# A change to a kernel

A Trainium2 kernel in raw Bass. Each change is traced through the code before it is run; then its result is given, and at the end why.

## The inputs

From the reference program:

~~~python
kernel_name = 'mk_macaron_d1_jaxref_r8_7b21a2'
_drawn_inputs = setup_inputs
def setup_inputs(seed: int=0):
    np.random.seed(seed)
    _w = jnp.asarray
    def _L0_attn_setup():
        import jax, jax.numpy as jnp
        import numpy as np
        HIDDEN = 256
        N_HEADS = 16
        N_KV_HEADS = 4
        HEAD_DIM = 128
        THETA = 10000.0
        MASK_NEG = -2.3819763e+38
        def apply_rotary_emb(x, theta=THETA):
            B, S, H, D = x.shape
            half = D // 2
            freqs = 1.0 / theta ** (jnp.arange(0, D, 2, dtype=jnp.float32) / D)
            ang = jnp.arange(S, dtype=jnp.float32)[:, None] * freqs[None, :]
            cos = jnp.cos(ang)[None, :, None, :]
            sin = jnp.sin(ang)[None, :, None, :]
            xf = x.astype(jnp.float32)
            x1, x2 = (xf[..., :half], xf[..., half:])
            real = x1 * cos - x2 * sin
            imag = x1 * sin + x2 * cos
            return jnp.concatenate([real, imag], axis=-1).astype(x.dtype)
        key = jax.random.key(seed)
        k1, k2, k3 = jax.random.split(key, 3)
        B, S = (2, 256)
        lim_qkv = 1.0 / np.sqrt(HIDDEN)
        lim_o = 1.0 / np.sqrt(N_HEADS * HEAD_DIM)
        x = jax.random.normal(k1, (B, S, HIDDEN), dtype=jnp.float32)
        Wqkv = jax.random.uniform(k2, (HIDDEN, (N_HEADS + 2 * N_KV_HEADS) * HEAD_DIM), minval=-lim_qkv, maxval=lim_qkv, dtype=jnp.float32)
        Wo = jax.random.uniform(k3, (N_HEADS * HEAD_DIM, HIDDEN), minval=-lim_o, maxval=lim_o, dtype=jnp.float32)
        return {'x': x, 'Wqkv': Wqkv, 'Wo': Wo}
    _L0_attn_in = _L0_attn_setup()
    def _L0_ffn_setup():
        import jax, jax.numpy as jnp
        import numpy as np
        B, T, D, F, E, K = (2, 128, 256, 96, 16, 2)
        key = jax.random.key(seed)
        k0, k1, k2, k3, k4 = jax.random.split(key, 5)
        scale = 0.02
        return {'x': jax.random.normal(k0, (B, T, D), dtype=jnp.float32), 'router_w': jax.random.normal(k1, (D, E), dtype=jnp.float32) * scale, 'gate_w': jax.random.normal(k2, (E, D, F), dtype=jnp.float32) * scale, 'up_w': jax.random.normal(k3, (E, D, F), dtype=jnp.float32) * scale, 'down_w': jax.random.normal(k4, (E, F, D), dtype=jnp.float32) * scale}
    _L0_ffn_in = _L0_ffn_setup()
    _d = {'L0_attn_x': _L0_attn_in['x'], 'L0_attn_Wqkv': _L0_attn_in['Wqkv'], 'L0_attn_Wo': _L0_attn_in['Wo'], 'L0_ffn_router_w': _L0_ffn_in['router_w'], 'L0_ffn_gate_w': _L0_ffn_in['gate_w'], 'L0_ffn_up_w': _L0_ffn_in['up_w'], 'L0_ffn_down_w': _L0_ffn_in['down_w']}
    _x0 = _d['L0_attn_x']
    _d['L0_attn_x'] = jax.random.normal(jax.random.fold_in(jax.random.key(seed), 1), (4, 512, 256), dtype=_x0.dtype)
    del _x0
    return _d
def setup_inputs(seed=0):
    import zlib
    import numpy as np
    out = dict(_drawn_inputs(seed))
    spreads = {}
    factors = {'L0_ffn_router_w': 8.0,
     'L0_ffn_gate_w': 7.789,
     'L0_ffn_up_w': 7.719,
     'L0_ffn_down_w': 7.69}
    for name, (base, spread) in spreads.items():
        noise = np.random.default_rng([zlib.crc32(name.encode()), seed]).standard_normal(out[name].shape)
        drawn = base * np.exp(spread * noise) if base else spread * noise
        out[name] = jnp.asarray(drawn.astype(out[name].dtype))
    for name, factor in factors.items():
        out[name] = (out[name] * factor).astype(out[name].dtype)
    return out
~~~

## The kernel

This version passes the check below. Parts that the changes do not touch are left out, as marked.

~~~python
from contextlib import ExitStack
import concourse.bass as bass
import numpy as np
from concourse import mybir
F32 = mybir.dt.float32
F32R = mybir.dt.float32r
BF16 = mybir.dt.bfloat16
I32 = mybir.dt.int32
ALU = mybir.AluOpType
ACT = mybir.ActivationFunctionType
AX_X = mybir.AxisListType.X
P = 128
EPS = 1e-5
class Pool:
    def __init__(self, z, p, n, b0, b1, tiles, halves):
        self.p, self.n, self.b0, self.b1, self.tiles, self.halves = p, n, b0, b1, tiles, halves
        self.nt = (b1 - b0) * z.T
        self.t0 = b0 * z.T
        self.nh = self.nt // 2
        self.pairs = 2 * self.nt * P
        self.tokens = n * z.N + self.t0
        self.ns = z.E - 1 + -(-(2 * self.nt * P - (z.E - 1)) // P)
        self.end = tiles + self.ns
class Sizes:
    def __init__(self, x, wqkv, wo, router, gate):
        self.B, self.S, self.D = x
        self.E, _, self.F = gate
        self.T = self.S // P
# ... lines 29 to 40 left out
def program(nc, A, z, ctx):
    B, S, D, E, F, T, K, G, KV, N = z.B, z.S, z.D, z.E, z.F, z.T, z.K, z.G, z.KV, z.N
    pools = []
    for n, b0, b1 in ((0, 0, 1), (0, 1, B), (1, 0, B - 1), (1, B - 1, B)):
        before = pools[-1] if pools else None
        pools.append(Pool(z, len(pools), n, b0, b1, before.end if before else 0,
                          before.halves + before.nh if before else 0))
    MT = max(q.nt for q in pools)
# ... lines 49 to 56 left out
    def routing(at, name):
        nt = MT if name == "C" else N
        return {
            "L": sb("L" + name, [P, MT * E], F32, at),
            "cf": sb("cf" + name, [P, K * E + E + 1], F32, at),
            "stats": sb("fstats" + name, [P, nt, 6], F32, at),
            "mv": sb("fmv" + name, [P, 5, nt], F32, at),
            "rs": sb("frs" + name, [P, 4, nt], F32, at),
# ... lines 65 to 78 left out
    with ExitStack() as own:
        sb("wF_below", [P, 40, 512], F32, own)
        lxC = sb("lxC", [P, 1, 512], F32, own)
        C = routing(own, "C")
# ... lines 83 to 87 left out
    xf = sb("xf", [P, K, S], F32)
# ... lines 89 to 107 left out
    prob1 = sb("prob1", [P, G, S], F32)
    prob0 = sb("prob0", [P, G, S - P], F32)
    prob = [prob0, prob1]
    ropeB = sb("ropeB", [P, 2, S], F32)
    cos = sb("cos", [P, S], F32)
    sin = sb("sin", [P, S], F32)
# ... lines 114 to 187 left out
    pt_hi = sem("pt_hi")
    pt_lo = sem("pt_lo")
    pv_done = sem("pv_done")
    a_hi = sem("a_hi")
    a_lo = sem("a_lo")
    wo_done = sem("wo_done")
    xadd_done = sem("xadd_done")
    UB = KV * T
    PB = KV * T * (T + 1) // 2
    SBANK, TBANK, OBANK, WBANK, JBANK = 0, 3, 5, 6, 7
    LAST_TILES = 2, 3, 1, 0
    def tile_of(b, k):
        return LAST_TILES[k % T] if b == B - 1 and LAST_GROUP <= k < UB else k % T
    def tiles_before(k, b=0):
        g, i = divmod(k, T)
        return g * T * (T + 1) // 2 + sum(tile_of(b, g * T + u) + 1 for u in range(i))
    def bank_of(m):
        return SBANK + (1 if m == UB * G - 1 else m % 3)
    def bank_before(m):
        M = UB * G
        return next(d for d in range(1, 9) if bank_of((m - d) % M) == bank_of(m % M))
    KCOL, VCOL, VALUES = G, G + 1, G + 2
    LAST_GROUP = UB - T
    LN_GROUP = KV - 2
    ORDER = {
        "pe": """
        S,0,0 S,0,1 T,-1,0 V,-2,2 W,-3,1 T,-1,1 J,0,4 S,0,2 V,-1,0 T,-1,2 S,0,3 V,-1,1 W,-2,0 T,-1,3 S,1,0 S,1,1
        V,-1,2 J,0,0 W,-2,1 V,-1,3 T,0,0 S,1,2 S,1,3 S,2,0 J,0,1 W,-1,0 V,0,0 T,1,0 S,2,1 S,2,2 W,-1,1 J,0,2
        T,1,1 S,2,3 V,1,0 W,0,0 S,3,0 J,0,3 W,0,1 T,2,0 V,1,1 S,3,1 J,0,5 T,2,1 S,3,2 V,2,0 J,0,6 S,3,3 T,2,2
        W,1,0 V,2,1""",
        "act": """
        pt_hi,-1,0 exp,0,0 exp,0,1 a_hi,-2,0 pt_hi,-1,1 Ja,0,4 pt_hi,-1,2 exp,0,2 exp,0,3 pt_hi,-1,3 exp,1,0
        rope_hi,0,4 exp,1,1 Ja,0,0 a_hi,-1,0 pt_hi,0,0 exp,1,2 exp,1,3 rope_hi,0,0 exp,2,0 Ja,0,1 pt_hi,1,0
        exp,2,1 a_hi,0,0 exp,2,2 pt_hi,1,1 rope_hi,0,1 Ja,0,2 exp,2,3 exp,3,0 Ja,0,3 rope_hi,0,2 pt_hi,2,0
        a_hi,1,0 exp,3,1 Ja,0,5 pt_hi,2,1 exp,3,2 Ja,0,6 rope_hi,0,3 pt_hi,2,2 exp,3,3""",
        "dve": """
        pt_lo,-2,2 x_add2,-3,0 max,0,0 recip,-1,0 max,0,1 pt_lo,-1,0 x_add,-3,1 a_lo,-2,0 x_add2,-3,1 pt_lo,-1,1
        Jd,0,4 max,0,2 max,0,3 pt_lo,-1,2 x_add,-2,0 max,1,0 x_add2,-2,0 pt_lo,-1,3 recip,0,0 max,1,1 Jd,0,0
        x_add,-2,1 x_add2,-2,1 max,1,2 a_lo,-1,0 pt_lo,0,0 max,1,3 max,2,0 Jd,0,1 x_add,-1,0 recip,1,0
        x_add2,-1,0 max,2,1 max,2,2 pt_lo,1,0 x_add,-1,1 a_lo,0,0 x_add2,-1,1 Jd,0,2 max,2,3 pt_lo,1,1 x_add,0,0
        x_add2,0,0 max,3,0 recip,2,0 Jd,0,3 x_add,0,1 x_add2,0,1 max,3,1 pt_lo,2,0 a_lo,1,0 max,3,2 pt_lo,2,1
        max,3,3 Jd,0,6 x_add,1,0""",
        "pool": """
        PM,0,4 PL,0,4 PM,0,0 PL,0,0 PM,0,1 PL,0,1 PM,0,2 PL,0,2 PM,0,3 PL,0,3""",
    }
    ORDER_LAST = {
        "pe": """
        S,0,0 S,0,1 T,-1,0 V,-2,2 W,-3,1 T,-1,1 S,0,2 T,-1,2 S,0,3 V,-1,0 W,-2,0 V,-1,1 T,-1,3 S,1,0 V,-1,2 W,-2,1
        T,0,0 S,1,1 V,-1,3 T,0,1 S,1,2 V,0,0 W,-1,0 T,0,2 S,1,3 V,0,1 W,-1,1 S,2,0 V,0,2 T,1,0 S,2,1 T,1,1 S,2,2
        V,1,0 W,0,0 T,1,2 S,2,3 V,1,1 W,0,1 T,1,3 S,3,0 V,1,2 S,3,1 T,2,0 V,1,3 S,3,2 T,2,1 S,3,3 V,2,0 W,1,0
        V,2,1 T,3,0 W,1,1 V,3,0 W,2,0 W,2,1""",
        "act": """
        pt_hi,-1,0 exp,0,0 exp,0,1 a_hi,-2,0 pt_hi,-1,1 pt_hi,-1,2 exp,0,2 exp,0,3 pt_hi,-1,3 pt_hi,0,0 exp,1,0
        a_hi,-1,0 pt_hi,0,1 exp,1,1 pt_hi,0,2 exp,1,2 exp,1,3 a_hi,0,0 pt_hi,1,0 exp,2,0 pt_hi,1,1 exp,2,1 exp,2,2
        pt_hi,1,2 exp,2,3 pt_hi,1,3 exp,3,0 pt_hi,2,0 exp,3,1 a_hi,1,0 pt_hi,2,1 exp,3,2 exp,3,3 pt_hi,3,0 a_hi,2,0
        a_hi,3,0""",
        "dve": """
        pt_lo,-2,2 x_add2,-3,0 max,0,0 recip,-1,0 max,0,1 pt_lo,-1,0 x_add,-3,1 a_lo,-2,0 x_add2,-3,1 pt_lo,-1,1
        max,0,2 pt_lo,-1,2 max,0,3 x_add,-2,0 x_add2,-2,0 pt_lo,-1,3 recip,0,0 max,1,0 pt_lo,0,0 x_add,-2,1
        x_add2,-2,1 max,1,1 a_lo,-1,0 pt_lo,0,1 max,1,2 x_add,-1,0 x_add2,-1,0 pt_lo,0,2 max,1,3 x_add,-1,1
        max,2,0 x_add2,-1,1 recip,1,0 a_lo,0,0 pt_lo,1,0 max,2,1 pt_lo,1,1 max,2,2 x_add,0,0 x_add2,0,0 max,2,3
        pt_lo,1,2 x_add,0,1 max,3,0 x_add2,0,1 recip,2,0 pt_lo,1,3 max,3,1 pt_lo,2,0 a_lo,1,0 max,3,2 pt_lo,2,1
        max,3,3 x_add,1,0 x_add2,1,0 recip,3,0 pt_lo,3,0 a_lo,2,0 x_add,1,1 x_add2,1,1 x_add,2,0 x_add2,2,0
        a_lo,3,0 x_add,2,1 x_add2,2,1""",
        "pool": "",
    }
    def group_order(engine, g, table=None, first=False):
        out, due = [], carried.get((engine, g - 1), [])
        for item in (table or ORDER)[engine].split():
            what, unit, n = item.split(",")
            k, n = int(unit) + g * T, int(n)
            out.append((what, k, n))
            due = [(wait - 1, w) for wait, w in due]
            if what == "recip":
                out += [("ln", k, step) for step in (LN_FIRST if first else LN_AT).get(k, ())]
            if g == LN_GROUP and what in ("J", "Ja", "Jd") and n == VALUES:
                due = [(after, (what, k, -1 - kk)) for kk, after in enumerate(AX_AFTER[what])]
            out += [w for wait, w in due if wait == 0]
            due = [(wait, w) for wait, w in due if wait > 0]
        carried[engine, g] = due
# ... lines 268 to 274 stand in the diff
    JB = JN, (G + 1) * KV, JN - KV
    FIRST = [KCOL, *range(G), VCOL, VALUES]
    def task_count(k, col):
        more, k = divmod(k, UB)
        n = order.index((k, col))
        ropes = sum(0 <= c < VCOL for _, c in order[:n])
        dv = sum(c != VCOL for _, c in order[:n])
        return G + 3 + more * JB[0] + n, G + 1 + more * JB[1] + ropes, G + 2 + more * JB[2] + dv
    def first_counts(r):
        return [r, min(r, G + 1), min(r, G + 1)]
    def counts_of(b, k, col, counts):
        return counts or [JB[i] * b + v for i, v in enumerate(task_count(k, col))]
    def values_use(g):
        if g == 0:
            return G + 2
        n = next(n for n, (k, c) in enumerate(order) if c == VALUES and k // T == g - 1)
        return G + 2 + sum(c != VCOL for _, c in order[:n + 1])
    def wo_bank(b, k, half):
        return OBANK if half == 1 and k == UB - 1 and b == B - 1 else WBANK
    def bank_of_task(k, c):
        return JBANK if k >= 0 or c[0] % 2 == 0 else OBANK
    def rope_slot(col):
        return FIRST.index(col) % 2
    def slot_left(col):
        return 0 if col == KCOL else 1
    def projected(g):
        return G + 3 + JN * (B - 1) + sum(n >= 0 and k < g * T for k, n in order)
    PT_SLOT, A_SLOT, ODD, EVEN, XH = 0, 8, 12, 24, 36
    def set_base(g):
        return EVEN if g % 2 == 0 else ODD
    def q_at(g, h, part):
        return wF[:, set_base(g) + 2 * h + part]
    def k_at(g, part):
        return wF[:, set_base(g) + 2 * G + part]
    def first_q(g, h):
        return wF_raw[:, set_base(g) + 2 * h, 0:P]
    def first_k(g):
        return wF_raw[:, set_base(g) + 1, 0:P]
    def v_at(g, part):
        return wF[:, set_base(g) + 2 * G + 2 + part]
    def pT_at(n, part):
        return wF[:, PT_SLOT + 2 * (n % 4) + part]
    def a_at(k, part):
        return wF[:, A_SLOT + 2 * (k % 2) + part]
    def xh_at(kk):
        return wF[:, XH + kk]
    def xl_at(kk):
        return wF[:, XH + K + kk]
    def qkv_w(g, col, k, part):
        at = (col % 2) * D + k * P
        return wA[:, 2 * (3 * g + col // 2) + part, at:at + P]
    def wo_w(g, h, part):
        hq = G * g + h
        at = (hq % 2) * D
        return wA[:, 2 * (z.UQ + hq // 2) + part, at:at + D]
    SCALE = float(P) ** -0.5
    HP = P // 2
    wF_flat = wF_raw[:].rearrange("p a c -> p (a c)")
    wA_flat = wA_raw[:].rearrange("p a c -> p (a c)")
    GU_AT, DN_AT = (0, 12 * 512), (12 * 512, EVEN * 512)
    def gu_w(n, at, width):
        return (wF_flat, wA_flat)[n][:, bass.ds(at + GU_AT[n], width)]
    def dn_w(n, at, width):
        return wF_flat[0:F, bass.ds(at + DN_AT[n], width)]
    def tile_at(q, s):
        r = s % XR
        if r >= 7:
            return work[:, (r - 7) * RW:(r - 6) * RW]
        flat, base = ((wF_flat, 20 * 512), (wA_flat, 27 * 512))[q.n]
        return flat[:, base + r * RW:base + (r + 1) * RW]
    def rows_of(q):
        if q.p == 2:
            return rowC[:]
        flat, at = (wF_flat, 24 * 512 + q.t0 * RW) if q.n == 0 else (wA_flat, 24 * 512)
        return flat[:, at:at + q.nt * RW].rearrange("p (j c) -> p j c", c=RW)
    def row(q, j):
        return rows_of(q)[:, j, 0:D]
    def a0_row(t):
        return xf[:].rearrange("p k s -> p (k s)")[:, t * D:(t + 1) * D]
    def zeros():
        return wA_flat[:, 24 * 512:24 * 512 + RW]
    ROUTE = [O, O, C, O]
    def plane(q, i):
        flat = ROUTE[q.p]["L"][:] if i == 0 else ROUTE[q.p]["lg"][:, i - 1]
        return flat[:, span(q)[0] * E:span(q)[1] * E].rearrange("p (t e) -> p t e", e=E)
    def per_token(q, name, i):
        return ROUTE[q.p][name][:, i, span(q)[0]:span(q)[1]]
    chosen = {}
    FIRST_HALVES = 4
    def span(q):
        return chosen.get(q.p, (0, q.nt))
    def row_weights(q):
        return rows_of(q)[:, :, D:D + 1].rearrange("p j o -> p (j o)")
    def gap(q, i):
        return per_token(q, "lm", (5 if q.p == 0 else 3) + i)
    def onehot(q, i):
        return ROUTE[q.p]["mb"][:, i, 0:q.nt * E]
    def router_w(q, k):
        return ROUTE[q.p]["cf"][:, k * E:(k + 1) * E]
    def falling(q):
        return ROUTE[q.p]["cf"][:, K * E:(K + 1) * E]
    def slot_index(q):
        return ROUTE[q.p]["cf"][:, (K + 1) * E:(K + 1) * E + 1]
    def upper(q):
        return ROUTE[q.p]["cb"][:, 0:P]
    def ones(q):
        return ROUTE[q.p]["cb"][:, P:2 * P]
    def resets(q):
        at = 2 * P if q.nt == MT else 2 * P + MT * E
        return ROUTE[q.p]["cb"][:, at:at + q.nt * E]
    def lx(q, h):
        return lxC[:, 0] if q.p == 2 else wF_raw[:, 34 + (q.halves + h) % 2]
    XBANKS, GUBANKS, HBANK, YBANK, LXBANKS, A0BANKS = (0, 1), (3, 4), 2, 6, (7, 6), (JBANK, OBANK)
    LOGBANKS = (2, 5, None, 5)
    def rank_bank(q):
        return third_bank(RANKS) if q.p == 2 else LOGBANKS[q.p]
    def lx_bank(q, h):
        return LXBANKS[(q.halves + h) % 2] if q.n == 0 else third_bank(h) if q.p == 2 else JBANK
    def logits_at(q, h, halves=1):
        if q.p == 2:
            return ps[:, third_bank(h), 0:2 * E]
        bank = GUBANKS[1] if q.p == 1 and h < FIRST_HALVES else LOGBANKS[q.p]
        return ps[:, bank, 2 * h * E:2 * (h + halves) * E]
    def ranks_at(q):
        return ps[:, rank_bank(q), MT * E:MT * E + q.nt * E]
    def counts_at(q):
        return ps[:, rank_bank(q), 2 * MT * E:2 * MT * E + E]
    def copies(q, h):
        return (1, 2 + (h >= FIRST_HALVES), 4 + h, 4 + pools[2].nh)[q.p]
    def x_at(s):
        return ps[:, XBANKS[s % 2], 0:K * P]
    def gu_ps(s):
        return ps[:, GUBANKS[s % 2]]
    def h_at(s):
        return ps[0:F, HBANK, 0:P]
    def y_at(s):
        return ps[:, YBANK, 0:D]
    def unit(u):
        return wA[:, 2 * u], wA[:, 2 * u + 1], wA_raw[:, 2 * u + 1]
    GU_PARTS, DN_PARTS = 4, 2
    W_LANDED = 16 * (GU_PARTS + DN_PARTS)
    def head_of(engine):
        return [(w, k, n) for w, k, n in group_order(engine, 0) if k >= 0]
    def spread(items, extra, start=0.0, end=1.0):
        items = list(items)
        L = len(items)
        at = [int(L * (start + (end - start) * j / max(len(extra), 1))) for j in range(len(extra))]
        for j, (a, e) in enumerate(zip(at, extra)):
# ... lines 423 to 435 stand in the diff
                items = spread(items, [("power", 0, (5, 7)[b - 1])], 0.65, 0.7)
            if g == 3 and b > 0 and engine == "dve":
                items = spread(spread(items, [("early", b - 1, n) for n in range(4)], 0.05, 0.55),
                               [("early", b - 1, n) for n in (4, 5)], 0.85, 0.9)
            if (b, g) in GATHERS and engine == "pool":
                items = spread(items, [("gather", 0, j) for j in GATHERS[b, g]], 0.0, 0.5 if g == 1 else 1.0)
            if (b, g) == (0, 1) and engine in ("act", "dve"):
# ... lines 443 to 470 stand in the diff
        return TBANK + (tiles_before(g * T + i) + j + 1) % 2
    def third_tile(h):
        g, i, j = LOGIT_AFTER[h]
        return (B - 1) * PB + tiles_before(g * T + i) + j
    def third_pool(engine, g, items):
        due = [(int(len(items) * (start + (end - start) * j / len(steps))), n)
               for start, end, steps in SHARES[engine].get(g, []) for j, n in enumerate(steps)]
        out, after = [], AFTER[engine].get(g, {})
        for at, (what, k, n) in enumerate(items):
            out += [("third", 0, step) for place, step in due if place == at]
            out.append((what, k, n))
            step = after.get(f"{what},{k - (g or KV) * T},{n}")
            if step is not None:
                out.append(("third", 0, step))
        return out + [("third", 0, step) for place, step in due if place >= len(items)]
    def tail_of(engine):
        out = []
# ... lines 488 to 495 stand in the diff
        first, second = pools[2 * n:2 * n + 2]
        for i in range(-2, first.ns + second.ns + 2):
            q, at = (first, i) if i < first.ns else (second, i - first.ns)
            yield q, at, first.tiles + i
    def has_tile(n, at):
        return pools[2 * n].tiles <= at < pools[2 * n + 1].end
    def pool_of(at):
        return next(q for q in pools if at < q.end)
    def yo(s):
        at = 36 * 512 + (s % RING) * D
        return wA_flat[:, at:at + D]
    def loaded(s):
        return 16 * (s // XR + 1)
    def stored(s):
        return 16 * (s // RING + 1)
    def last_in(r, end):
        return max(s for s in range(end) if s % RING == r)
    LOAD_FROM, SPLIT_FROM, LATE = 1, 9, z.UA - 2
    def split_at(at):
        u, odd = divmod(at - SPLIT_FROM, 2)
        return u if odd == 0 and 0 <= u < LATE else None
    def load_at(at):
        u, odd = divmod(at - LOAD_FROM, 2)
        return u if odd == 0 and 0 <= u < LATE else None
    def pair(n, j):
        if n == 1:
            return divmod(j, 2)
        b, r = divmod(j, 2 * T)
        k, t = divmod(r, T)
        return b * T + t, k
    def gathers_of(q):
        return range(2 * q.t0, 2 * (q.t0 + q.nt))
    def accumulated(k):
        return 16 * (k + 1)
    ADD_FROM = 7
    def gathered(j):
        return wF_flat[:, (j % GR) * D:(j % GR + 1) * D]
    NORMS = [O["rs"][:, :, pools[p].t0:pools[p].t0 + pools[p].nt] for p in (0, 1)] + [rs[:]] * (2 * B - 2)
    NORMS += [C["rs"][:, :, 0:T], O["rs"][:, :, 0:T]]
    NORMS = list(enumerate(NORMS))
    chain = {"n": 0, "norms": 0}
    block = ctx.enter_context(nc.Block())
    def gate_up_weights(engine, n):
        width = E * z.GU // GU_PARTS
        for i in range(GU_PARTS):
            engine.dma_start((wF_flat, wA_flat)[n][:, GU_AT[n] + i * width:GU_AT[n] + (i + 1) * width],
                             A["wgu"][:, i * width:(i + 1) * width]).then_inc(w_in[n], 16)
    def down_weights(engine, n):
        width = E * D // DN_PARTS
        for i in range(DN_PARTS):
            engine.dma_start(wF_flat[0:F, DN_AT[n] + i * width:DN_AT[n] + (i + 1) * width],
                             A["wdn"][:, i * width:(i + 1) * width]).then_inc(w_in[n], 16)
    @block.sync
    def _(sp):
        def router_constants(q):
            sp.dma_start(ROUTE[q.p]["cf"][:], A["cf"]).then_inc(cf_in, 16)
        def rank_constants(q):
            sp.dma_start(ROUTE[q.p]["cb"][:], A["cb"]).then_inc(cb_in, 16)
        def zero_rows(n):
            end = pools[n].pairs
            sp.dma_start(xs[n][end:end + P, :], zeros()).then_inc(zero_out[n], 16)
        def load_tile(q, s):
            at = q.tiles + s
            if s == 0:
                sp.wait_ge(begin_done, q.p + 1)
            first = nc.values_load(begin[s:s + 1, q.p:q.p + 1], engines=[mybir.EngineType.SP], min_val=0, max_val=q.pairs,
                                   skip_runtime_bounds_check_because="the table holds the least of that and a place")
            if s == 0:
                sp.wait_ge(scattered[q.p], 16 * q.nt)
                if q.n == 0:
                    sp.wait_ge(zero_out[q.p], 16)
            if at >= XR:
                sp.wait_ge(y_evac, at - XR + 1)
            sp.dma_start(tile_at(q, at), xs[q.p][bass.ds(first, P), :]).then_inc(xg_in[at % XR], 16)
        def store_tile(q, s):
            at = q.tiles + s
            sp.wait_ge(y_evac, at + 1)
            sp.dma_start(ys[q.p][s * P:(s + 1) * P, :], yo(at)).then_inc(y_out[at % RING], 16)
        def tiles(first, second, then=lambda: None):
            loads = [(first, s) for s in range(first.ns)] + [(second, s) for s in range(second.ns)]
# ... lines 576 to 627 left out
    def _(act):
# ... lines 629 to 733 left out
        def rope_hi(b, k, col, counts=None):
# ... lines 735 to 740 left out
            first, dst, part = (first_k(g), k_at(g, 0), slice(0, S)) if col == KCOL else \
                               (first_q(g, col), q_at(g, col, 0), slice(P, S))
# ... lines 743 to 752 left out
        def pt_his(b, k, j):
# ... lines 754 to 758 left out
            nc.scalar.activation(pT_at(tb, 0), ps[:, TBANK + tb % 2], ACT.Copy).then_inc(pt_hi, 1)
        def a_his(b, k):
# ... lines 761 to 763 left out
            nc.scalar.activation(a_at(k, 0), ps[:, OBANK], ACT.Copy).then_inc(a_hi, 1)
        def do(b, items):
            for what, k, n in items:
                if what == "exp":
                    exp(b, k, n)
                elif what == "pt_hi":
                    pt_his(b, k, n)
                elif what == "a_hi":
# ... lines 772 to 796 left out
        for h in range(1, pools[1].nh):
            lx_copy(pools[1], h)
            for j in range(2 * h + 4, min(2 * h + 6, pools[1].nt)):
# ... lines 800 to 808 left out
    def _(dve):
# ... lines 810 to 877 left out
        def route(q, part):
            if part == 0:
                dve.wait_ge(lcopy_done, copies(q, span(q)[1] // 2 - 1))
                dve.wait_ge(cf_in, 16 * (1 if q.p < 2 else q.p))
                pick_top(q, 0)
            elif part == 1:
                pick_first(q)
            elif part == 2:
                pick_out(q, 0)
                link(nc.vector.scalar_tensor_tensor(plane(q, 0), plane(q, 2), -3.0e38, plane(q, 0), ALU.mult, ALU.add))
            elif part == 3:
                pick_top(q, 1)
            elif part == 4:
                pick_first(q)
            elif part == 5:
                pick_out(q, 1)
                ins = nc.vector.tensor_tensor(gap(q, 0), per_token(q, "lm", 1), per_token(q, "lm", 0), ALU.subtract)
                if span(q)[1] == q.nt:
                    ins.then_inc(gap_done, 1)
            else:
                if q.p == 1:
                    dve.wait_ge(rank_done, 1)
                dve.wait_ge(cb_in, 16 * (1 if q.p < 2 else q.p))
                link(nc.vector.tensor_tensor(onehot(q, 0).rearrange("p (e t) -> p t e", e=E), plane(q, 2), plane(q, 3),
                                             ALU.add))
                nc.vector.tensor_tensor_scan(onehot(q, 1), resets(q), onehot(q, 0), 0.0, ALU.mult, ALU.add)\
                  .then_inc(onehot_done, 1)
        def places(q, part):
            r = ROUTE[q.p]
            te, end, base, scratch, count, first, back = (r["ex"][:, i] for i in range(7))
            place = r["L"][:, 0:q.nt * E]
# ... lines 909 to 913 left out
            elif part == 1:
                nc.vector.scalar_tensor_tensor(
                    place.rearrange("p (e t) -> p e t", e=E),
                    first.rearrange("p (e o) -> p e o", o=1).broadcast_to([P, E, q.nt]), 1.0,
                    ranks_at(q).rearrange("p (e t) -> p e t", e=E), ALU.mult, ALU.add).then_inc(rank_read, 1)
                dve.wait_ge(rank_read, q.p + 1)
            elif part == 2:
# ... lines 921 to 925 left out
                nc.vector.tensor_copy(r["to"][:, :, at:at + q.nt], r["pf"][:, :, 0:q.nt]).then_inc(to_done, 1)
# ... lines 927 to 943 left out
            else:
                for k in range(2):
                    moved = per_token(q, "lm", 2)
                    link(nc.vector.tensor_tensor(plane(q, 1), plane(q, 2 + k),
                                                 back.rearrange("p (o e) -> p o e", o=1).broadcast_to([P, q.nt, E]),
                                                 ALU.mult))
                    link(nc.vector.tensor_reduce(moved, plane(q, 1), AX_X, ALU.add))
                    link(nc.vector.tensor_tensor(r["pf"][:, k, 0:q.nt], r["pf"][:, k, 0:q.nt], moved, ALU.subtract))
                nc.vector.tensor_copy(pos[:, :, q.t0:q.t0 + q.nt], r["pf"][:, :, 0:q.nt]).then_inc(pos_done, 1)
        def shares(q):
# ... lines 954 to 956 left out
            nc.vector.tensor_scalar(wgt[:, q.t0:q.t0 + q.nt], tanh, -0.25, 0.25, ALU.mult, ALU.add)\
# ... lines 958 to 987 left out
                for kk in range(K):
                    dve.wait_ge(ax_hi, kk + 1)
                    nc.vector.tensor_tensor(xl_at(kk), ps[:, A0BANKS[kk]], xh_at(kk).bitcast(F32), ALU.subtract)\
                      .then_inc(ax_lo, 1)
                dve.wait_ge(tab_in, 32)
            r, odd = divmod(i - 29, 2)
            if odd == 0 and 0 <= r <= G:
                rope_lo(r)
            r, odd = divmod(i - 25, 2)
            if odd == 0 and 0 <= r <= G:
                task(0, -1, FIRST[r], counts=first_counts(r))
            elif i == 25 + 2 * (G + 2) + 1:
                task(0, -1, VALUES, counts=first_counts(G + 2))
        def last_pool(i):
            q, r = pools[3], O
            m, s = r["mv"][:, :, 0:T], r["rs"][:, :, 0:T]
            if i in (0, 1):
                norm_stats(r["stats"][:], B - 1, 2 * i, 2 * i)
                norm_stats(r["stats"][:], B - 1, 2 * i + 1, 2 * i + 1)
            elif i == 2:
                mean_start(r["stats"][:, 0:T], m)
            elif i == 3:
                rsqrt_start(m, s)
                rsqrt_step(s)
            elif i in (4, 5):
                rows(q, 2 * (i - 4), 2 * (i - 3))
            elif i == 10:
                lcopy(q, 0)
                route(q, 0)
            elif 11 <= i < 17:
                route(q, i - 10)
            elif i == 18:
                shares(q)
                places(q, 0)
            elif 19 <= i < 23:
                places(q, i - 18)
        def experts(n):
            for q, i, at in steps(n):
                if q.p == 2 and i == 0:
                    x_add(B - 1, UB - 1, 0)
                    x_add(B - 1, UB - 1, 1)
                if has_tile(n, at):
                    h(at)
                if q.p == 2 and i == 0:
                    x_add(B - 1, UB - 1, 2)
                    x_add(B - 1, UB - 1, 3)
                    dve.wait_ge(xadd_done, G * UB * B)
                if has_tile(n, at - 2):
                    evacuate(pool_of(at - 2), at - 2)
                if n == 0 and split_at(at - 1) is not None:
                    weights_low(split_at(at - 1))
                if q.p == 1:
                    first_norm(i)
                elif q.p == 2:
                    last_pool(i)
                elif q.p == 3 and ADD_FROM <= i:
                    gather_add(i - ADD_FROM)
        def gather_add(j):
            t, k = pair(1, j)
            xs_t = x[:, t // T, t % T]
            dve.wait_ge(gat_in[j % GR], 16 * (j // GR + 1))
            if k == 1:
                dve.wait_ge(gadd_done, j)
            nc.vector.tensor_tensor(xs_t, xs_t, gathered(j), ALU.add).then_inc(gadd_done, 1)
        def third(n):
            q, r = pools[2], C
            m, s = r["mv"][:, :, 0:T], r["rs"][:, :, 0:T]
            if n < 2:
                if n == 0:
                    dve.wait_ge(proj_done, projected(0))
                    dve.wait_ge(xadd_done, G * UB * (B - 1))
                norm_stats(r["stats"][:], B - 2, 2 * n, 2 * n)
                norm_stats(r["stats"][:], B - 2, 2 * n + 1, 2 * n + 1)
            elif n == 2:
                mean_start(r["stats"][:, 0:T], m)
            elif n == 3:
                rsqrt_start(m, s)
            elif n == 4:
                rsqrt_step(s)
            elif n == 5:
# ... lines 1068 to 1091 stand in the diff
                    dve.wait_ge(xadd_done, G * UB * (b + 1))
                norm_stats(stats, b, 2 * n, 2 * n)
                norm_stats(stats, b, 2 * n + 1, 2 * n + 1)
            elif n == 2:
                mean_start(stats, mv)
            elif n == 3:
                rsqrt_start(mv, rs)
            elif n == 4:
                rsqrt_step(rs)
            else:
                own = slice(b * T, (b + 1) * T)
                nc.vector.scalar_tensor_tensor(early[:, 0, own], mv[:, 0], -1.0, rs[:, 1], ALU.mult, ALU.mult)
                nc.vector.tensor_copy(early[:, 1, own], rs[:, 1]).then_inc(ln_done, 1)
        def task(b, k, col, counts=None):
            c = counts_of(b, k, col, counts)
            g = k // T + 1
            bank = bank_of_task(k, c)
            if col < 0:
                dve.wait_ge(proj_act, c[0] + 1)
                nc.vector.tensor_tensor(xl_at(-1 - col), ps[:, bank], xh_at(-1 - col).bitcast(F32), ALU.subtract)\
                  .then_inc(proj_dve, 1)
                return
            if col == VALUES:
                dve.wait_ge(proj_act, c[0] + 1)
                nc.vector.tensor_tensor(v_at(g, 1), ps[:, bank], v_at(g, 0).bitcast(F32), ALU.subtract).then_inc(proj_dve, 1)
                return
            dve.wait_ge(proj_done, c[0] + 1)
            r = c[1]
            if r >= 2:
                dve.wait_ge(q_lo, r - slot_left(col))
            nc.vector.scalar_tensor_tensor(xf[:, rope_slot(col)], ps[:, bank], 1.0 if col == KCOL else SCALE, cos[:],
                                           ALU.mult, ALU.mult).then_inc(proj_dve, 1)
        def rope_lo(r):
            dve.wait_ge(q_hi, r + 1)
            hi, lo = (k_at(0, q) if FIRST[r] == KCOL else q_at(0, FIRST[r], q) for q in (0, 1))
            part = slice(0 if FIRST[r] == KCOL else P, S)
            nc.vector.tensor_tensor(lo[:, part], xf[:, r % 2, part], hi[:, part].bitcast(F32), ALU.subtract)\
              .then_inc(q_lo, 1)
        def maximum(b, k, h):
            i = tile_of(b, k)
            m = b * UB * G + k * G + h
            dve.wait_ge(s_done, m + 1)
            if not (b == 0 and k < 2):
                dve.wait_ge(exp_done, m - 2 * G + 1)
            nc.vector.tensor_reduce(nmax[:, k % 2, h:h + 1], ps[:, bank_of((k * G + h) % (UB * G)), 0:(i + 1) * P],
                                    AX_X, ALU.max, negate=True).then_inc(nmax_done, 1)
        def pt_los(b, k, j):
            tb = tiles_before(k, b) + j
            n = b * PB + tb
            dve.wait_ge(pt_hi, n + 1)
            nc.vector.tensor_tensor(pT_at(tb, 1), ps[:, TBANK + tb % 2], pT_at(tb, 0).bitcast(F32), ALU.subtract).then_inc(pt_lo, 1)
        def reciprocal_sum(b, k):
            dve.wait_ge(exp_done, b * UB * G + (k + 1) * G)
            if not (b == 0 and k < 4):
                dve.wait_ge(xadd_done, G * UB * b + G * (k - 3))
            nc.vector.reciprocal(rinv[:, k % 4], ssum[:, k % 2]).then_inc(recip_done, 1)
        def a_los(b, k):
            dve.wait_ge(a_hi, b * UB + k + 1)
            nc.vector.tensor_tensor(a_at(k, 1), ps[:, OBANK], a_at(k, 0).bitcast(F32), ALU.subtract).then_inc(a_lo, 1)
        def x_add(b, k, h):
            dve.wait_ge(wo_done, (G // 2) * (b * UB + k) + h // 2 + 1)
            dve.wait_ge(recip_done, b * UB + k + 1)
            if not (b == 0 and k == 0 and h == 0):
                dve.wait_ge(xadd_done, G * (b * UB + k) + h)
            b, k_own = (b + k // UB, k % UB) if k >= 0 else (b - 1, k % UB)
            at = (h % 2) * D
            i = tile_of(b, k_own)
            nc.vector.scalar_tensor_tensor(x[:, b, i], ps[:, wo_bank(b, k, h // 2), at:at + D], rinv[:, k % 4, h:h + 1],
                                           x[:, b, i], ALU.mult, ALU.add).then_inc(xadd_done, 1)
        def do(b, items):
            for what, k, n in items:
                if what == "max":
                    maximum(b, k, n)
                elif what == "recip":
                    reciprocal_sum(b, k)
                elif what == "pt_lo":
                    pt_los(b, k, n)
                elif what == "a_lo":
                    a_los(b, k)
                elif what in ("x_add", "x_add2"):
                    x_add(b, k, 2 * n + (what == "x_add2"))
# ... lines 1173 to 1197 left out
        def sort_norm(q):
            m, s = (O[name][:, :, q.t0:q.t0 + q.nt] for name in ("mv", "rs"))
# ... lines 1200 to 1203 left out
            mean_start(O["stats"][:, q.t0:q.t0 + q.nt], m)
# ... lines 1205 to 1214 left out
        def second_choices(first, last):
            lcopy(pools[1], first // 2)
            chosen[1] = (first, last)
            for part in range(6):
                route(pools[1], part)
            del chosen[1]
        lcopy(pools[0], 0)
        for part in range(7):
            if part == 3:
                second_norm()
            route(pools[0], part)
        shares(pools[0])
        for part in range(5):
            places(pools[0], part)
        second_choices(0, 2 * FIRST_HALVES)
        second_choices(2 * FIRST_HALVES, pools[1].nt)
        route(pools[1], 6)
        shares(pools[1])
        for part in range(5):
            places(pools[1], part)
# ... lines 1235 to 1243 left out
    def _(pool):
        def power(n, r):
# ... lines 1246 to 1250 left out
        def scatter(q, n):
            at = q.tokens + n
            if n == 0:
# ... lines 1254 to 1257 left out
                pool.wait_ge(xn_done[q.p], q.nt)
            if n < q.nt:
                nc.gpsimd.indirect_dma_start(out=xs[q.p][:], out_offset=place_of(q, 0, n), in_=rows_of(q)[:, n],
                                             in_offset=None).then_inc(first_in[at % FR], 16)
            if n >= SECOND:
                t, was = n - SECOND, at - SECOND
# ... lines 1264 to 1296 left out
        def rope_lo(b, k, col, counts=None):
# ... lines 1298 to 1301 left out
            part = slice(0 if col == KCOL else P, S)
            nc.gpsimd.tensor_tensor(lo[:, part], xf[:, rope_slot(col), part], hi[:, part].bitcast(F32), ALU.subtract)\
              .then_inc(q_lo, 1)
        def do(b, items):
            for what, k, n in items:
# ... lines 1307 to 1312 left out
                elif what == "power":
                    power(*NORMS[n])
# ... lines 1315 to 1318 left out
        power(*NORMS[0])
        power(*NORMS[1])
        for q in pools[0:2]:
            for n in range(q.nt + SECOND):
# ... lines 1323 to 1325 left out
        power(*NORMS[2])
# ... lines 1327 to 1329 left out
        do(0, spread(head_of("pool"), [("gather", 0, j) for j in range(2 * T, 3 * T)], 0.0, 0.7))
# ... lines 1331 to 1333 left out
        power(*NORMS[2 * B + 1])
        for n in range(pools[3].nt + SECOND):
# ... lines 1336 to 1340 left out
    def _(pe):
# ... lines 1342 to 1344 left out
        def logit_transposes(q, h):
            at = q.halves + h
            pe.wait_ge(xn_done[q.p], 2 * h + 2)
            if q.p == 2:
                pe.wait_ge(pt_lo, third_tile(h))
# ... lines 1350 to 1370 left out
        def ranks(q):
# ... lines 1372 to 1374 left out
            if q.p == 2:
                pe.wait_ge(pt_lo, third_tile(RANKS))
# ... lines 1377 to 1380 left out
            mm(R.rearrange("p (e t) -> p e t", e=E)[:, :, 1:q.nt], ones(q), by_tile[:, :, 0:q.nt - 1], False, True)
            mm(counts_at(q), ones(q), by_tile[:, :, q.nt - 1], True, True).then_inc(rank_done, 1)
# ... lines 1383 to 1504 left out
        def prob_transposes(b, k, j):
            tb = tiles_before(k, b) + j
            if not (b == 0 and tb < 2):
                pe.wait_ge(pt_lo, b * PB + tb - 1)
# ... lines 1509 to 1518 left out
        def values_of(b, k, j):
# ... lines 1520 to 1522 left out
            pe.wait_ge(pt_lo, b * PB + tb + 1)
# ... lines 1524 to 1549 left out
        def do(b, items):
            for what, k, n in items:
                if what == "S":
# ... lines 1553 to 1555 left out
                elif what == "V":
                    values_of(b, k, n)
                elif what == "W":
# ... lines 1559 to 1589 left out
def layouts(L0_attn_x, L0_attn_Wqkv, L0_attn_Wo, L0_ffn_router_w, L0_ffn_gate_w, L0_ffn_up_w, L0_ffn_down_w):
# ... lines 1591 to 1595 left out
    B, S, D, T, K, H, KV, G, E, F, N = z.B, z.S, z.D, z.T, z.K, z.H, z.KV, z.G, z.E, z.F, z.N
# ... lines 1597 to 1603 left out
    ang = np.arange(S, dtype=f)[None, :] * freqs[:, None]
# ... lines 1605 to 1622 left out
def kernel(**inputs):
# ... lines 1624 to 1626 left out
    arrays = {f"in_{name}": a for name, a in arrays.items()}
    nc = bacc.Bacc("TRN2", target_bir_lowering=False, num_devices=1)
    dram = {name[3:]: nc.dram_tensor(name, a.shape, mybir.dt.from_np(a.dtype), kind="ExternalInput").ap()
            for name, a in arrays.items()}
# ... lines 1631 to 1633 left out
    return y.transpose(0, 2, 1, 3).reshape(z.B, z.S, z.D)
~~~

## The check

Each version is built for the chip and then run in the instruction-level simulator with its race detector on. The run must end, and the outputs must be finite and agree with the reference within bounds. A version can fail by a data race, a semaphore race, a deadlock, NaN or inf, wrong values, a read of memory that it has not written, or a refusal by the build. The simulator fills memory that was never written with NaN and refuses most reads of bytes that still belong to an earlier tile.

## Change 1, to the kernel above

~~~diff
--- before.py
+++ after.py
@@ -268,7 +268,7 @@
         return out
     AX_AFTER = {"J": (3, 7), "Ja": (2, 5), "Jd": (2, 6)}
     LN_AT = {3: (0,), 4: (1,), 5: (2,), 6: (3,), 8: (5,), 9: (6,), 10: (7,)}
-    LN_FIRST = {5: (0,), 6: (1,), 7: (2, 3), 9: (5, 6), 10: (7,)}
+    LN_FIRST = {6: (0,), 7: (1, 2), 8: (3,), 9: (5, 6), 10: (7,)}
     carried = {}
     order = [(k, n) for g in range(KV) for w, k, n in group_order("pe", g) if w == "J"]
     JN = len(order)
@@ -423,13 +423,14 @@
             items.insert(a + j, e)
         return items
     SPLIT_LATE = {"act": (0.3, 0.6), "dve": (0.5, 0.8)}
-    GATHERS = {(0, 1): range(12, 16), (0, 2): range(16, 20), (0, 3): range(20, 26), (1, 1): range(26, 32)}
+    GATHERS = {(0, 1): range(12, 16), (0, 2): range(16, 20), (0, 3): range(20, 24), (1, 2): range(24, 28),
+               (1, 4): range(28, 32)}
     def turn_of(engine, b):
         out = []
         for g in range(1, KV + 1):
             items = group_order(engine, g, first=b == 0)
             if b == 0 and g == 2 and engine == "pool":
-                items = spread(items, [("power", 0, 3)], 0.2, 0.3)
+                items = spread(items, [("power", 0, 3)], 0.35, 0.4)
             elif b > 0 and g == 1 and engine == "pool":
                 items = items + [("power", 0, (4, 6)[b - 1])]
             if g == 3 and b > 0 and engine == "pool":
@@ -443,28 +444,29 @@
                 items = spread(items, [("weights", 0, u) for u in range(LATE, z.UA)], *SPLIT_LATE[engine])
             if b == B - 2 and g == KV:
                 items = third_pool(engine, g - KV, items)
+                if engine == "pool":
+                    items = spread(items, [("power", 0, 2 * B)], 0.8, 0.85)
             out += items
         return out
     SECOND = 3
     EARLY_ROWS = 8
     SHARES = {
         "pe": {},
-        "act": {0: [(0.05, 0.4, range(8))], 1: [(0.2, 0.4, range(12, 16))]},
-        "dve": {0: [(0.76, 0.86, range(2)), (0.9, 1.0, range(2, 4))],
-                1: [(0.04, 0.1, range(4, 6)), (0.4, 1.0, range(12, 18))],
-                2: [(0.02, 0.4, range(18, 25)), (0.7, 0.9, range(26, 29))]},
-        "pool": {3: [(0.0, 0.0, range(12 + SECOND))]},
+        "act": {0: [(0.05, 0.4, range(8))], 1: [(0.0, 0.2, range(12, 16))]},
+        "dve": {0: [(0.64, 0.7, range(2)), (0.74, 0.78, range(2, 4)), (0.9, 0.95, range(4, 6))],
+                1: [(0.52, 0.98, range(12, 19))], 2: [(0.22, 0.5, range(20, 23))]},
+        "pool": {2: [(0.3, 1.0, range(8))], 3: [(0.0, 0.0, range(8, 12 + SECOND))]},
     }
     AFTER = {
-        "pe": {0: {"T,0,0": 0, "S,2,0": 1, "T,1,0": 2, "W,-1,1": 3, "T,1,1": 4, "W,0,0": 5},
-               1: {"T,-1,3": 6, "V,-1,2": 7, "T,1,0": 8, "W,-1,1": 9, "T,1,1": 10, "W,0,0": 11}, 2: {"T,1,0": 12}},
-        "act": {0: {"pt_hi,0,0": 8, "pt_hi,1,0": 9, "pt_hi,1,1": 10},
-                1: {"pt_hi,-1,3": 11, "pt_hi,1,0": 16, "pt_hi,1,1": 17}, 2: {"a_hi,0,0": 18}},
-        "dve": {0: {"max,2,0": 6, "x_add2,-1,1": 7, "x_add2,0,0": 8}, 1: {"max,1,1": 9, "x_add2,-1,1": 10, "x_add2,0,0": 11},
-                2: {"pt_lo,1,0": 25}},
+        "pe": {0: {"T,0,0": 0, "S,2,0": 1, "T,1,0": 2, "W,-1,1": 3, "T,1,1": 4, "W,0,0": 5, "T,2,0": 6, "V,1,1": 7},
+               1: {"T,-1,3": 8, "V,-1,2": 9, "T,0,0": 10, "S,2,0": 11}, 2: {"T,-1,1": 12}},
+        "act": {0: {"pt_hi,0,0": 8, "pt_hi,1,0": 9, "pt_hi,1,1": 10, "pt_hi,2,0": 11},
+                1: {"pt_hi,-1,3": 16, "pt_hi,0,0": 17}, 2: {"pt_hi,-1,3": 18}},
+        "dve": {0: {"max,2,0": 6, "x_add2,-1,1": 7, "x_add2,0,0": 8, "pt_lo,2,0": 9},
+                1: {"max,1,1": 10, "max,2,0": 11}, 2: {"pt_lo,-1,1": 19}},
         "pool": {},
     }
-    LOGIT_AFTER = [(0, 0, 0), (0, 1, 0), (0, 1, 1), (1, -1, 3), (1, 1, 0), (1, 1, 1), (2, 1, 0)]
+    LOGIT_AFTER = [(0, 0, 0), (0, 1, 0), (0, 1, 1), (0, 2, 0), (1, -1, 3), (1, 0, 0), (2, -1, 1)]
     RANKS = len(LOGIT_AFTER) - 1
     def third_bank(h):
         g, i, j = LOGIT_AFTER[h]
@@ -488,8 +490,6 @@
         for g in range(1, KV):
             items = [i for i in group_order(engine, g, ORDER_LAST if g == KV - 1 else None)
                      if not (i[0] in ("J", "Ja", "Jd") and i[2] < 0) and i[0] != "ln"]
-            if g == 1 and engine == "pool":
-                items = [("power", 0, 2 * B)] + items
             out += third_pool(engine, g, items)
         return out
     def steps(n):
@@ -1068,24 +1068,16 @@
                 rsqrt_end(m, s)
             elif n < 12:
                 lcopy(q, n - 6)
-            elif n < 18:
-                chosen[q.p] = (0, 2 * T)
+            elif n < 19:
                 route(q, n - 12)
-                del chosen[q.p]
-            elif n < 24:
-                chosen[q.p] = (2 * T, q.nt)
-                route(q, n - 18)
-                del chosen[q.p]
-            elif n == 24:
-                route(q, 6)
-            elif n == 25:
+            elif n == 19:
                 places(q, 0)
                 places(q, 1)
-            elif n == 26:
+            elif n == 20:
                 shares(q)
                 places(q, 2)
             else:
-                places(q, n - 24)
+                places(q, n - 18)
         def early_norm(b, n):
             if n < 2:
                 if n == 0:
~~~

### Trace

1. The hunks, in order.
 - `LN_FIRST`: in turn 0 the "ln" steps 0 to 3 on the vector queue move from recip 5, 6, 7 to recip 6, 7, 8.
 - `GATHERS`: rows 24 to 31 on the gpsimd queue move to turn 1, groups 2 and 4. `("power", 0, 3)` moves from 0.2 to 0.35 of group 2.
 - `turn_of`: `("power", 0, 2 * B)` enters turn B-2, group KV, at 0.8. The fifth hunk drops it from `tail_of`.
 - `SHARES`, `AFTER`, `LOGIT_AFTER`: places of the pool-2 steps on all four queues, and through `third_bank` the PSUM banks TBANK and TBANK+1.
 - `third`: routing goes in one pass (steps 12 to 18), `places` shifts to steps 19 to 22, and `chosen` is no longer set here.

2. Sizes: S = 512, D = 256, B = 4, so T = 4; E = 16, K = 2, KV = 4, G = 4, UB = 16. Pool 2 is `(1, 0, B - 1)`: nt = 12, nh = 6. `EARLY_ROWS = 8` fits batches 0 and 1, and `third(0..5)` normalizes batch B-2 = 2.

3. `LN_FIRST` with the power move: does Pool raise power 3 between its start and its use? Step 3 now follows recip 8 (group 2, `recip,0,0`), and step 5 follows recip 9 (`recip,1,0`). Pool's group 2 has 10 items, so power 3 goes to int(3.5) = 3, after `PM,0,0` and before `PL,0,0`. The work ahead of it is projection column 4 and the PM of column 0, neither of which is printed to need step 5. No cycle shows, but the body of `power` is left out.

4. `GATHERS`: `pair(0, j)` gives b = j // 8, so j = 24 to 31 are batch 3. The ranges still cover 12 to 31 once each, in order. Batch 3's "ln" comes in turn 2, after turn 1 group 4. The gather body is left out; the order of issue holds.

5. PE steps against `LOGIT_AFTER`. Even steps are transposes of h, and each sits on its tile: `T,0,0`:0, `T,1,0`:2, `T,1,1`:4, `T,2,0`:6, then group 1 `T,-1,3`:8 and `T,0,0`:10, then group 2 `T,-1,1`:12. `LOGIT_AFTER` lists the same seven. `third_bank` takes the bank opposite tile tb, which tile tb-1 used, and `pe.wait_ge(pt_lo, third_tile(h))` demands that all tiles up to tb-1 were read. The logits step precedes the next T in each case, for example `V,1,1` (step 7) before `T,2,1`. How the next T waits for the bank to be read out is in left-out lines.

6. ACT rows in group 1: the list has 42 items, `(0.0, 0.2, range(12, 16))` gives places 0, 2, 4, 6, and `pt_hi,-1,3` (step 16) is item 9. If those four steps are the last four rows, as the counts suggest, `xn_done` ≥ 10 for h = 4 can be met in time, given that batch 2's norm ended.

7. That norm is on the vector queue, in `SHARES["dve"][0]`: `(0.64, 0.7, range(2)), (0.74, 0.78, range(2, 4)), (0.9, 0.95, range(4, 6))`. Do steps 0 and 1 come after batch 2 is complete? Step 0 runs:
 `dve.wait_ge(xadd_done, G * UB * (B - 1))`, that is 4·16·3 = 192.
 Each `x_add` ends `.then_inc(xadd_done, 1)`, and waits for `G * (b * UB + k) + h` first, so the count reaches 192 with the add of b = 2, k = 15, h = 3. In turn 2, group 4, unit -1 is k = 15, and that add is the item `x_add2,-1,1` (h = 2·1 + 1 = 3).

8. The place. Is the item list longer than the ORDER text, which would push step 0 later? For turn 2, group 4, `turn_of` adds nothing on the dve queue before `third_pool`: "early" needs g == 3, the late weights need (0, 1). `group_order` adds "ln" only at k = 3 to 10, while recips here have k = 15 to 18. Carried J items start only in `LN_GROUP` = 2; with `AX_AFTER` (2, 6) they are spent within group 3. So L is the plain ORDER count: 10, 11, 10, 11, 11, 3 by rows, 56 in all.

9. Numbered from 0: the first row is 0 to 9, the second 10 (`Jd,0,4`) to 20 (`Jd,0,0`), the third 21 to 30 (`recip,1,0`). The fourth is 31 `x_add2,-1,0`, 32 `max,2,1`, 33 `max,2,2`, 34 `pt_lo,1,0`, 35 `x_add,-1,1`, 36 `a_lo,0,0`, 37 `x_add2,-1,1`, 38 `Jd,0,2`, and on to 41.
 Step 0: int(56 · 0.64) = int(35.84) = 35. Step 1: int(56 · 0.67) = 37.
 `third_pool` emits a due step before the item of that place: `out += [("third", 0, step) ...]` and then `out.append((what, k, n))`. Step 0 is therefore queued before `x_add,-1,1`, with `x_add2,-1,1` two items later still.

10. Value at that point: 2·64 for batches 0 and 1, 15·4 for k = 0 to 14 of batch 2, and h = 0 and 1 of k = 15 (items 29 and 31): 128 + 60 + 2 = 190. The wait is for 192. Could another engine supply the two? The printed increments of `xadd_done` are in the vector engine's `x_add`, and the later `dve.wait_ge(xadd_done, G * UB * B)` = 256 equals the number of those adds, leaving no other source. The Trainium skill gives the vector engine a strict FIFO queue, so items 35 and 37 cannot pass the wait. The old place, int(56 · 0.76) = 42, was past item 37, which confirms the indexing.

11. What follows the stall: no more max, pt_lo or x_add. ACT's exp needs `nmax`, PE's `prob_transposes` need `pt_lo`, and Pool's power 8 needs `rsqrt_start`, which is third step 3 behind the stuck one. All queues come to rest.

12. Remaining places. One-pass `route(q, 0)` waits `copies(q, span(q)[1] // 2 - 1)`; with `chosen` empty, span is (0, 12), h = 5, so all six lcopies are required. On the dve queue lcopy 11 is after `max,2,0` (item 27) of group 1, and step 12 is at int(L · 0.52) of about 56, which is 29, so that order holds. `route(q, 6)` at step 18 handles all twelve tokens, as before. `places(q, n - 18)` gives 3 and 4 for n = 21 and 22, in line with the old 27 and 28. Pool's split, scatter steps 0 to 7 in group 2 and the rest in group 3, keeps its order; its readiness depends on left-out lines.

13. Forecast: the certain fault is step 0 of `third` on the vector queue, waiting for 192 when the last two increments stand behind it on that same queue. It does not depend on timing, and it is reached in turn 2, before any changed pool-2 routing. No build refusal or earlier race shows in the printed lines. The run should stop in a deadlock.

Verdict before the run: it deadlocks (chance of passing: 3 in 100).

### Result

The version deadlocked.

~~~text
DeadlockException: Deadlock detected!
simulate(): machine quiescent with 17 timeline(s) still parked — deadlock:
  Core 0: DVE waits for an instruction of its own.
  Core 0: DVE is stuck at I-7645 (BNStats, kernel.py:820): xadd_done (Sem251) is 190 and must be >= 192. DVE I-7650 (TensorScalarPtr, kernel.py:1151) would add 1, but comes 3 instructions after this wait, on the same engine; 65 more instructions would add to it.
  Core 0: PE is stuck at I-16192 (Matmult, kernel.py:1508): lcopy_done (Sem149) is 4 and must be >= 5. DVE I-7660 (TensorCopy, kernel.py:865) would ad
~~~

## Trying a fix

Steps 7 to 10 found it: DVE's I-7645 is `third` step 0, `xadd_done` 190 of 192, ahead of its own add. Its share must start past item 37. Likely a second such place: tail-group-2 step 20 precedes `max,0,3`, which ACT needs before its step 18.

~~~diff
--- before.py
+++ after.py
@@ -454,6 +454,6 @@
         "pe": {},
         "act": {0: [(0.05, 0.4, range(8))], 1: [(0.0, 0.2, range(12, 16))]},
-        "dve": {0: [(0.64, 0.7, range(2)), (0.74, 0.78, range(2, 4)), (0.9, 0.95, range(4, 6))],
-                1: [(0.52, 0.98, range(12, 19))], 2: [(0.22, 0.5, range(20, 23))]},
+        "dve": {0: [(0.68, 0.72, range(2)), (0.74, 0.78, range(2, 4)), (0.9, 0.95, range(4, 6))],
+                1: [(0.52, 0.98, range(12, 19))], 2: [(0.34, 0.5, range(20, 23))]},
         "pool": {2: [(0.3, 1.0, range(8))], 3: [(0.0, 0.0, range(8, 12 + SECOND))]},
     }
~~~

Step 0 now goes in at int(56 · 0.68) = 38, behind `x_add2,-1,1`, and step 1 at 39, ahead of steps 2 and 3. Step 20 moves from 12 to 19, past `max,0,3` and `pt_lo,-1,3`, so the likely `tanh` wait in `shares` can end; scatters then start later, but no printed DVE item before 19 needs Pool's stalled work. The main risk is a left-out wait in the tail, never reached before. Chance of passing: 82 in 100.

The patched version passed the check.

The run confirms that batch 2's norm is now reached after its adds and that the tail ends; it was not run on a chip. The patch cures the first fault and gives up a little of the earlier start: steps 0 and 1 move from 35 and 37 to 38 and 39. Moving steps 20 to 22 from 12, 17, 22 to 19, 22, 25 is a guess at the left-out body of `shares`; no run tested it alone.

## Why change 1 failed

The rule is that a wait cannot be met by an increment queued behind it on the same in-order queue. It comes from the code, the message and the Trainium skill's page on the tensor engine, where the vector queue is strict FIFO. What protected the lines before was only the fraction 0.76, which happened to land past the last add. By that rule a chip would hang too (not run).

The trace in hindsight. Steps 7 to 10 decided it, and their arithmetic recounts. A side slip stands in step 1: "The fifth hunk drops it from `tail_of`"; that is the fourth of five hunks, the fifth changes `third`. Step 3 names the work ahead of power 3 too narrowly: with 11 items in that list the `GATHERS` spread also puts gathers 16 and 17 ahead of it, and their waits are left out. Step 5 calls every even PE step a transpose of h; pool 2 has nh = 6, so h ends at 5, and step 12, at index `RANKS` = 6, is the ranks step. The "twelve tokens" of step 12 are twelve tiles of 128 tokens. None of these has a bearing on the finding. Step 11 named `pt_lo` for PE; the message shows PE parked on `lcopy_done`, which the same stall explains, since the next copy, step 7, follows `x_add2,-1,1`. Steps 3, 4, 5, 6 and 12 leaned on left-out bodies (`power`, the gathers, ACT rows, bank release, scatter). The patched version's pass shows that the placements it keeps do not fail this check. Step 12 placed the routing but did not set `shares` in vector step 20 against ACT step 18, which comes after `exp,0,3`. If `shares` waits for that step, the failing version held a second cycle there; its run stopped before reaching it, and the patched version moves step 20 away.

To carry over. When a change moves a wait earlier on an in-order queue, or an increment later, find both places, as integers where a fraction of a list sets them. Then check that the count does not need an increment that is queued behind the wait, or one on another queue that itself waits for work behind it.
